# A change to a kernel

A Trainium2 kernel in raw Bass. Each change is traced through the code before it is run; then its result is given, and at the end why.

## The inputs

The reference program's inputs, by name, type and shape:

~~~text
x: float32 [4, 512, 256]
ctx_1024: float32 [4, 512, 256]
L0_xattn_Wq: float32 [256, 256]
L0_xattn_bq: float32 [256]
L0_xattn_Wk: float32 [256, 256]
L0_xattn_bk: float32 [256]
L0_xattn_Wv: float32 [256, 256]
L0_xattn_bv: float32 [256]
L0_xattn_Wo: float32 [256, 256]
L0_xattn_bo: float32 [256]
L0_ffn_norm_w: float32 [256]
L0_ffn_wq: float32 [256, 2048]
L0_ffn_keys: float32 [8, 64, 2, 128]
L0_ffn_expert_down: float32 [4096, 256]
L0_ffn_expert_up: float32 [4096, 256]
~~~

## The kernel

This version passes the check below. Parts that the changes do not touch are left out, as marked.

~~~python
import numpy as np
import concourse.bass as bass
from concourse import mybir
from contextlib import ExitStack
F32 = mybir.dt.float32
BF16 = mybir.dt.bfloat16
I32 = mybir.dt.int32
U32 = mybir.dt.uint32
ALU = mybir.AluOpType
ACT = mybir.ActivationFunctionType
AX = mybir.AxisListType
B, S, D = 4, 512, 256
NT = B * S
P = 128
KD = D // P
H, DK = 16, 16
HG = 4
NG = B * H // HG
TB = S // P
NSLOT = 6
QPART = (0, 0, 1, 1, 0, 2)
KPART = (0, 1, 0, 1, 2, 0)
SK = NSLOT * DK
MR = 2
EPS = 1e-5
FH, NK, TOPK = 8, 64, 16
NE = NK * NK
HP = FH * 2
JL = NE // P
TILES = NT // P
CH = 2
TC = CH * P
TK = 16
BPT = P // TK
PAIR = 2
TP = TK // PAIR
ROWS = [TOPK // (a + 1) for a in range(TOPK)]
NC = sum(ROWS)
SEGS = []
for _a, _n in enumerate(ROWS):
    if SEGS and SEGS[-1][2] == _n:
        SEGS[-1] = (SEGS[-1][0], SEGS[-1][1] + 1, _n, SEGS[-1][3])
    else:
        SEGS.append((_a, 1, _n, sum(ROWS[:_a])))
GONE = float(np.float32(-3.0e38))
PBITS, LOW = 25, 7
class Arena:
    def __init__(self, tensor, words):
        self.tensor, self.words, self.at = tensor, words, 0
    def take(self, words, dt=F32):
        a = self.at
        self.at += (words + 7) // 8 * 8
        assert self.at <= self.words, self.at
        v = self.tensor[:, a:a + words]
        return v if dt == F32 else v.bitcast(dt)
def build(nc, x, ctx_in, Wq, bq, Wk, bk, Wv, bv, Wo, bo, norm_w, wq, keys, down, up, out):
    ctx = ExitStack()
    with ctx:
        def sem(name):
            return ctx.enter_context(nc.semaphore(name))
        parts_d = nc.dram_tensor("parts_d", (B, 2, 3, D, S), BF16, kind="Internal").ap()
        mrow_d = nc.dram_tensor("mrow_d", (NG, MR * HG, S), BF16, kind="Internal").ap()
        x1_d = nc.dram_tensor("x1_d", (NT, D), F32, kind="Internal").ap()
        xn_d = nc.dram_tensor("xn_d", (P, KD, NT + P), F32, kind="Internal").ap()
        downT_d = nc.dram_tensor("downT_d", (P, KD, JL, P), F32, kind="Internal").ap()
        tok_d = nc.dram_tensor("tok_d", (TILES * P, 5 * P), BF16, kind="Internal").ap()
        WORDS = 53200
        mem = Arena(ctx.enter_context(nc.sbuf_tensor("mem", [P, WORDS], F32)), WORDS)
        psum = [ctx.enter_context(nc.psum_tensor(f"bank{i}", [P, 512], F32)) for i in range(8)]
        wqk = mem.take(KD * HP * NK).rearrange("p (k n) -> p k n", k=KD)
        identf = mem.take(P)
        identb = mem.take(P // 2, BF16)
        xs = mem.take(KD * P).rearrange("p (k t) -> p k t", k=KD)
        sim = mem.take(HP * NK)
        s16 = mem.take(HP * TOPK).rearrange("p (h c n) -> p h c n", h=FH, c=2)
        i16 = mem.take(HP * TOPK, I32).rearrange("p (h c n) -> p h c n", h=FH, c=2)
# ... lines 77 to 89 left out
        wres = mem.take(P)
        tok = mem.take(5 * P // 2, BF16).rearrange("p (c n) -> p c n", c=5)
        tokS = mem.take(5 * P // 2, BF16).rearrange("p (b c t) -> p b c t", b=BPT, c=5)
        iota = mem.take(P * PAIR // 2, BF16).rearrange("p (c t) -> p c t", c=P)
        mark = mem.at
        x_sb = [mem.take(TB * D).rearrange("p (t d) -> p t d", t=TB) for _ in range(3)]
        c_sb = [mem.take(TB * D).rearrange("p (t d) -> p t d", t=TB) for _ in range(2)]
        xn_sb = mem.take(TB * D).rearrange("p (t d) -> p t d", t=TB)
        xT = mem.take(KD * S).rearrange("p (k t) -> p k t", k=KD)
        cT = mem.take(KD * S).rearrange("p (k t) -> p k t", k=KD)
# ... lines 100 to 103 left out
        kst = [mem.take(HG * S // 2, BF16).rearrange("p (h t) -> p h t", h=HG) for _ in range(4)]
        v_sb = [mem.take(TB * H * 32).rearrange("p (t h c) -> p t h c", t=TB, h=H) for _ in range(2)]
        p_sb = [mem.take(HG * S).rearrange("p (h t) -> p h t", h=HG) for _ in range(3)]
        oT = [mem.take(S) for _ in range(2)]
        attn = mem.take(TB * D).rearrange("p (t d) -> p t d", t=TB)
        aT = mem.take(KD * S).rearrange("p (k t) -> p k t", k=KD)
        x1 = [mem.take(CH * D).rearrange("p (t d) -> p t d", t=CH) for _ in range(2)]
# ... lines 111 to 119 left out
        ones = mem.take(P)
        nmx = [mem.take(TB * HG).rearrange("p (t h) -> p t h", t=TB) for _ in range(2)]
        mres = mem.take(TB * HG).rearrange("p (t h) -> p t h", t=TB)
        mpart = [mem.take(TB * MR * HG // 2, BF16).rearrange("p (t c h) -> p t c h", t=TB, c=MR) for _ in range(2)]
        mrow = [mem.take(S // 2, BF16) for _ in range(2)]
        rden = mem.take(TB * HG).rearrange("p (t h) -> p t h", t=TB)
        st6 = mem.take(TB * 6).rearrange("p (t c) -> p t c", t=TB)
        mv = mem.take(TB * 2).rearrange("p (t c) -> p t c", t=TB)
        rstd = [mem.take(TB) for _ in range(2)]
        half = mem.take(TB)
        half_exp = mem.take(1)
        st6e = mem.take(CH * 6).rearrange("p (t c) -> p t c", t=CH)
        mve = mem.take(CH * 2).rearrange("p (t c) -> p t c", t=CH)
        chain = [mem.take(CH) for _ in range(6)]
        dn_sb = [mem.take(2 * D).rearrange("p (j d) -> p j d", j=2) for _ in range(2)]
        dT = [mem.take(KD * 2 * P).rearrange("p (k j e) -> p k j e", k=KD, j=2) for _ in range(2)]
        wq_sb = [mem.take(KD * 2 * P).rearrange("p (k n) -> p k n", k=KD) for _ in range(2)]
        ky_sb = [mem.take(2 * P).rearrange("p (c d) -> p c d", c=2) for _ in range(2)]
        wqT = mem.take(2 * KD * P).rearrange("p (c k f) -> p c k f", c=2, k=KD)
        kyT = mem.take(2 * NK).rearrange("p (c n) -> p c n", c=2)
        mem.at = mark
        downT = mem.take(KD * JL * P).rearrange("p (k j e) -> p k j e", k=KD, j=JL)
        up_sb = mem.take(JL * D).rearrange("p (j d) -> p j d", j=JL)
        coef = [mem.take(JL * TC).rearrange("p (j t) -> p j t", j=JL) for _ in range(2)]
        xm = [mem.take(KD * TC).rearrange("p (k t) -> p k t", k=KD) for _ in range(2)]
        oh = [mem.take(P * TK // 2, BF16).rearrange("p (a c t) -> p a c t", a=TP, c=P) for _ in range(2)]
        oj = [mem.take(JL * TK // 2, BF16).rearrange("p (a c t) -> p a c t", a=TP, c=JL) for _ in range(2)]
        ow = [mem.take(3 * JL * TK // 2, BF16).rearrange("p (w a c t) -> p w a c t", w=3, a=TP, c=JL)
              for _ in range(2)]
        gm = [mem.take(2 * TC).rearrange("p (j t) -> p j t", j=2) for _ in range(4)]
        tokT = [mem.take(5 * P // 2, BF16).rearrange("p (b c t) -> p b c t", b=BPT, c=5) for _ in range(4)]
        outT = mem.take(KD * TC).rearrange("p (k t) -> p k t", k=KD)
        xr = mem.take(CH * D).rearrange("p (t d) -> p t d", t=CH)
        SLOTS = NG + 5
        NA = 6
        TASKS = ([("search", h) for h in range(FH)] +  [("choose", s) for s in range(4)] +
                 [("keys", 0)] + [("extract", s) for s in range(4)])
        def spread(n_tiles, first, steps):
            n = n_tiles * len(TASKS)
            return [(first + t * (steps - first) // n, t // len(TASKS), *TASKS[t % len(TASKS)]) for t in range(n)]
        def choice_start(tile):
            return 2 * HG + 2 * tile
        choice = {}
        for _t in range(NA):
            for _s, _, _kind, _i in spread(1, 5, 32):
                choice.setdefault((choice_start(_t) + _s // 16, _s % 16), []).append((_t, _kind, _i))
        before = [(0, "xT", (0, 0)), (0, "xT", (0, 1)), (0, "cT", (0, 0)), (0, "cT", (0, 1)), (0, "proj", (0, 0)),
                  (0, "proj", (0, 1)), (0, "proj", (0, 2)), (0, "proj", (0, 3)), (0, "v", (0, 0)), (0, "v", (0, 1))]
        plan = []
        for g in range(SLOTS):
            b, r = g // HG, g % HG
            ev = []
            if 1 <= g <= NG:
                ev.append((3, "max", g - 1))
            if 3 <= g < NG + 3:
                ev.append((4, "oT", g - 3))
            if r == 0 and b + 1 < B:
                ev += [(11, "xT", (b + 1, 0)), (12, "xT", (b + 1, 1)), (13, "cT", (b + 1, 0)), (14, "cT", (b + 1, 1))]
            if r == 1 and b + 1 < B:
                ev += [(2 + 3 * n, "proj", (b + 1, n)) for n in range(4)]
            if r == 2 and b + 1 < B:
                ev += [(3, "v", (b + 1, 0)), (5, "v", (b + 1, 1))]
            if r == 2 and b >= 1:
                ev += [(8, "aT", (b - 1, 0)), (9, "aT", (b - 1, 1)), (12, "o", (b - 1, 0)), (14, "o", (b - 1, 1))]
            if r == 3 and b >= 1:
                ev += [(6, "yT", (b - 1, 0)), (8, "yT", (b - 1, 1))]
            if g % 2 == 0 and g >= choice_start(0):
                tile = (g - choice_start(0)) // 2
                if tile < NA:
                    ev += [(1, "sim", (tile, 0)), (2, "sim", (tile, 1))]
                if 1 <= tile <= NA:
                    ev.append((6, "tok", tile - 1))
            if g < JL // 2:
                ev.append((7, "down", g))
            if g < HP // 2:
                ev += [(9, "wqT", g), (10, "kyT", g), (15, "wqk", g)]
            plan.append(sorted(ev, key=lambda e: e[0]))
        order = {(n, i): e for e, (_, n, i) in enumerate(before + [e for s in plan for e in s])}
        misc_full = [sem("misc_full0"), sem("misc_full1")]
        misc_read = [sem("misc_read0"), sem("misc_read1")]
        def place(name, index):
            e = order[(name, index)]
            return e % 2, e // 2, psum[6 + e % 2]
        def wait_taken(eng, name, index):
            bank, n, _ = place(name, index)
            eng.wait_ge(misc_read[bank], n + 1)
        def wait_filled(eng, name, index):
            bank, n, ps = place(name, index)
            eng.wait_ge(misc_full[bank], n + 1)
            return ps, misc_read[bank]
        consts = sem("consts")
        w_ld = sem("w_ld")
        v_ld = sem("v_ld")
        o_ld = sem("o_ld")
        table = sem("table")
        x_ld = [sem(f"x_ld{i}") for i in range(3)]
        c_ld = [sem(f"c_ld{i}") for i in range(2)]
        ln_stat = sem("ln_stat")
        ln_rstd = sem("ln_rstd")
        ln_out = sem("ln_out")
        split = sem("split")
        split_own = sem("split_own")
        part_wr = [sem(f"part_wr{i}") for i in range(4)]
        st_ld = [sem(f"st_ld{i}") for i in range(4)]
        mr_wr = [sem(f"mr_wr{i}") for i in range(2)]
        mr_ld = [sem(f"mr_ld{i}") for i in range(4)]
        s_full = sem("s_full")
        s_max = sem("s_max")
        mp_done = sem("mp_done")
        t_full = sem("t_full")
        p_ready = sem("p_ready")
        pv_done = sem("pv_done")
# ... lines 232 to 238 left out
        x1_wr = [sem(f"x1_wr{i}") for i in range(2)]
        xn_wr = [sem(f"xn_wr{i}") for i in range(2)]
        dT_wr = [sem(f"dT_wr{i}") for i in range(2)]
        dn_ld = [sem(f"dn_ld{i}") for i in range(2)]
        wq_ld = [sem(f"wq_ld{i}") for i in range(2)]
        phase = sem("phase")
        HBN = 8
# ... lines 246 to 282 left out
        def pool_splits(b, n):
            return n // 2 if b == 0 else 4 * b + n - 2
        def parts_ready(eng, b, n):
            if b == 0 and n % 2:
                eng.wait_ge(split_own, 4 * (n // 2 + 1))
            else:
                eng.wait_ge(split, 4 * (pool_splits(b, n) + 1))
        def sim_filled(eng, tile):
            if isinstance(tile, int) and tile < NA:
                if tile >= 0:
                    wait_filled(eng, "sim", (tile, 1))
            else:
                eng.wait_ge(sim_mm, tile * 2 - (2 * NA - 2))
        def sim_taken(eng, tile):
            if isinstance(tile, int) and tile < NA:
                wait_taken(eng, "sim", (tile, 0))
                wait_taken(eng, "sim", (tile, 1))
            else:
                eng.wait_ge(sim_ev, tile * 2 - (2 * NA - 2))
        def tok_filled(eng, tile):
            if isinstance(tile, int) and tile < NA:
                if tile >= 0:
                    wait_filled(eng, "tok", tile)
            else:
                eng.wait_ge(tok_mm, tile - (NA - 1))
        OWN = [q for q in range(16) if q % 3 != 0]
        def block_weighed(eng, c):
            if isinstance(c, int) and c in OWN:
                eng.wait_ge(ow_own, OWN.index(c) + 1)
            elif isinstance(c, int) and c < 16:
                if c >= 0:
                    eng.wait_ge(ow_rdy, c + 1 - sum(o < c for o in OWN))
            else:
                eng.wait_ge(ow_rdy, c + (1 - len(OWN)))
        def product_made(eng, k, q):
            if q % 2:
                eng.wait_ge(m_pool, k * 8 + (q // 2 + 1))
            else:
                eng.wait_ge(m_rdy, k * 8 + (q // 2 + 1))
        def at_least(eng, s, value):
            if isinstance(value, int) and value <= 0:
                return
            eng.wait_ge(s, value)
        class Steps:
            def __init__(self, eng, s):
                self.eng, self.s, self.n = eng, s, 0
            def count(self, instruction):
                instruction.then_inc(self.s, 1)
                self.n += 1
                return self.n
            def after(self, n):
                self.eng.wait_ge(self.s, n)
            def all(self):
                if self.n:
                    self.after(self.n)
            def restart(self):
                if self.n:
                    self.after(self.n)
                    self.eng.sem_clear(self.s)
                    self.n = 0
        def runs(eng, run):
            run(-1, 3, NA, 4, -1)
            with eng.Fori(0, 2) as i:
                run(i * 2 + 2, 2, i * 3 + (NA + 4), 3, None)
            run(6, 1, TILES, 0, 6)
            run(7, 1, TILES, 0, 7)
            run(8, 1, TILES, 0, 8)
        def on(k, lo, hi):
            return k is None or lo <= k <= hi
        FEW = 5
        def walk(k0, n_slots, t0, n_tiles, kk0):
            tasks = spread(n_tiles, 0, 16 * n_slots)
            if kk0 == -1:
                tasks = [(16 * n // FEW if n < FEW else 16 + 32 * (n - FEW) // (len(tasks) - FEW), *tasks[n][1:])
# ... lines 357 to 376 left out
        def back(k, par, kk, q, lag):
            q -= lag
            if q >= 0:
                return k, par, kk, q
            return k - 1, 1 - par, None if kk is None else kk - 1, q + 16
        def weighing(q, tt):
            i0 = oj[q % 2].unsqueeze(1).to_broadcast([P, 3, TP, JL, PAIR])
            w = tt[:, q % BPT, 2:5, :].rearrange("p w (a t) -> p w a t", a=TP)
            return i0, w.unsqueeze(3).to_broadcast([P, 3, TP, JL, PAIR])
        block = ctx.enter_context(nc.Block())
        @block.sync
        def _(sp):
            def load_weight(n, src, done):
                sp.dma_start(w_sb[n], src.rearrange("(k p) n -> p k n", p=P)).then_inc(done, 16)
            def load_x(b):
                if b >= 3:
                    wait_taken(sp, "o", (b - 3, 1))
                sp.dma_start(x_sb[b % 3], x[b].rearrange("(t p) d -> p t d", p=P)).then_inc(x_ld[b % 3], 16)
                if b >= 2:
                    wait_taken(sp, "cT", (b - 2, 1))
                sp.dma_start(c_sb[b % 2], ctx_in[b].rearrange("(t p) d -> p t d", p=P)).then_inc(c_ld[b % 2], 16)
            def store_parts(b, n):
                parts_ready(sp, b, n)
                dst = parts_d[b, n % 2, :, (n // 2) * P:(n // 2 + 1) * P, :].rearrange("c p t -> p c t")
                sp.dma_start(dst, part[n % 2]).then_inc(part_wr[n], 16)
            def load_stacks(g):
                b, r = g // HG, g % HG
                for n in (2 * (r // 2), 2 * (r // 2) + 1):
                    sp.wait_ge(part_wr[n], 16 * (b + 1))
                if g >= 4:
                    sp.wait_ge(pv_done, 4 * (g - 3))
                for w, (dst, pick) in enumerate(((qst, QPART), (kst, KPART))):
                    for s, c in enumerate(pick):
                        src = parts_d[b, w, c, r * HG * DK:(r + 1) * HG * DK, :].rearrange("(h d) t -> d h t", d=DK)
                        sp.dma_start(dst[g % 4][s * DK:(s + 1) * DK], src).then_inc(st_ld[g % 4], 16)
            def relay_max(g):
                wait_taken(sp, "max", g)
                sp.dma_start(mrow_d[g], mrow[g % 2][0:MR * HG, :]).then_inc(mr_wr[g % 2], 16)
                sp.wait_ge(mr_wr[g % 2], 16 * (g // 2 + 1))
                sp.dma_start(qst[g % 4][SK:SK + MR], mrow_d[g].rearrange("(c h) t -> c h t", c=MR)).then_inc(mr_ld[g % 4], 16)
            def load_setup(n):
                if n < JL // 2:
                    if n >= 2:
                        wait_taken(sp, "down", n - 2)
                    src = down.rearrange("(p j) d -> p j d", j=JL)
                    sp.dma_start(dn_sb[n % 2], src[:, 2 * n:2 * n + 2, :]).then_inc(dn_ld[n % 2], 16)
                if n < HP // 2:
                    if n >= 2:
                        wait_taken(sp, "kyT", n - 2)
                    sp.dma_start(wq_sb[n % 2], wq.rearrange("(k p) n -> p k n", p=P)[:, :, n * 2 * P:(n + 1) * 2 * P])\
                      .then_inc(wq_ld[n % 2], 16)
                    sp.dma_start(ky_sb[n % 2][0:NK], keys[n]).then_inc(wq_ld[n % 2], 16)
            def store_half(b, e):
                n = 2 * b + e
                rows = slice(b * S + e * TC, b * S + (e + 1) * TC)
                sp.wait_ge(e_out, 2 * (n + 1))
                sp.dma_start(x1_d[rows, :].rearrange("(t p) d -> p t d", p=P), x1[e]).then_inc(x1_wr[e], 16)
                wait_taken(sp, "yT", (b, e))
                sp.dma_start(xn_d[:, :, rows], xnT[e]).then_inc(xn_wr[e], 16)
                if n == HBN - 1:
                    sp.dma_start(xn_d[:, :, NT:NT + P], xnT[e][:, :, TC - P:TC]).then_inc(xn_wr[e], 16)
            def load_sim_input(tile):
                if not isinstance(tile, int) or tile > 0:
                    sim_filled(sp, tile - 1)
                sp.dma_start(xs, xn_d[:, :, bass.ds(tile * P, P)]).then_inc(xs_ld, 16)
            def store_choice(tile):
                if isinstance(tile, int) and tile < NA:
                    wait_taken(sp, "tok", tile)
                else:
                    sp.wait_ge(tok_ev, tile - (NA - 1))
                sp.dma_start(tok_d[bass.ds(tile * P, P), :], tokS.rearrange("p b c t -> p (b c t)")).then_inc(tok_wr, 16)
            load_x(0)
            for n, src in enumerate((Wq, Wk)):
                load_weight(n, src, w_ld)
            for n, src in enumerate((bq, bk)):
                for k in range(KD):
                    sp.dma_start(bqk[:, n, k:k + 1], src[k * P:(k + 1) * P].rearrange("(p o) -> p o", o=1)).then_inc(w_ld, 16)
            load_weight(2, Wv, v_ld)
            load_setup(0)
            load_x(1)
            load_setup(1)
            load_weight(3, Wo, o_ld)
            sp.dma_start(bo_sb, bo.rearrange("(o n) -> o n", o=1).to_broadcast([P, D])).then_inc(o_ld, 16)
            for k in range(KD):
                sp.dma_start(bvT[:, k:k + 1], bv[k * P:(k + 1) * P].rearrange("(p o) -> p o", o=1)).then_inc(o_ld, 16)
                sp.dma_start(nw[:, k:k + 1], norm_w[k * P:(k + 1) * P].rearrange("(p o) -> p o", o=1)).then_inc(o_ld, 16)
            store_parts(0, 0)
            store_parts(0, 1)
            load_stacks(0)
            store_parts(0, 2)
            store_parts(0, 3)
            for g in range(SLOTS):
                b, r = g // HG, g % HG
                if 1 <= g <= NG:
                    relay_max(g - 1)
                if g + 1 < NG:
                    load_stacks(g + 1)
                if r == 3 and b + 2 < B:
                    load_x(b + 2)
                load_setup(g + 2)
                if r == 1 and b + 1 < B:
                    for n in range(4):
                        store_parts(b + 1, n)
                if r == 3 and b >= 1:
                    store_half(b - 1, 0)
                    store_half(b - 1, 1)
                if g < JL // 2:
                    wait_taken(sp, "down", g)
                    sp.dma_start(downT_d[:, :, 2 * g:2 * g + 2, :], dT[g % 2]).then_inc(dT_wr[g % 2], 16)
                tile = (g + 1 - choice_start(0)) // 2
                if g == choice_start(tile) - 1 and 0 <= tile < NA:
                    for e in range(2):
                        sp.wait_ge(xn_wr[e], 16 * (tile // TB + 1))
                    load_sim_input(tile)
                if g == choice_start(tile) and 1 <= tile <= NA:
                    store_choice(tile - 1)
            for s in (*x1_wr, xn_wr[0]):
                sp.wait_ge(s, 16 * B)
            sp.wait_ge(xn_wr[1], 16 * (B + 1))
            for s in dT_wr:
                sp.wait_ge(s, 16 * (JL // 4))
            sp.wait_ge(tok_wr, 16 * NA)
            sp.sem_inc(phase, 1)
            sp.wait_ge(phase, 5)
            def load_choice(tile, r):
                if isinstance(tile, int):
                    block_weighed(sp, (tile - 3) * BPT - 1)
                    block_weighed(sp, (tile - 3) * BPT - 2)
                    at_least(sp, oh_rdy, (tile - 3) * BPT * 2)
                sp.wait_ge(tok_wr, (tile + 1) * 16)
                sp.dma_start(tokT[r].rearrange("p b c t -> p (b c t)"), tok_d[bass.ds(tile * P, P), :]).then_inc(tokT_ld[r], 16)
            load_choice(0, 0)
            load_sim_input(NA)
            load_choice(1, 1)
            JQ = JL // 4
            for i in range(4):
                sp.dma_start(downT[:, :, i * JQ:(i + 1) * JQ, :], downT_d[:, :, i * JQ:(i + 1) * JQ, :]).then_inc(dt_ld[i], 16)
            for i in range(4):
                src = up.rearrange("(p j) d -> p j d", j=JL)[:, i * JQ:(i + 1) * JQ, :]
                sp.dma_start(up_sb[:, i * JQ:(i + 1) * JQ, :], src).then_inc(up_ld[i], 16)
            def run(*where):
                for q, k, par, kk, now in walk(*where):
                    if q == 0 and on(kk, 1, 8):
                        at_least(sp, out_wr, (k - 1) * 16)
                        sp.dma_start(xr, x1_d[bass.ds((k - 1) * TC, TC), :].rearrange("(t p) d -> p t d", p=P))\
                          .then_inc(xr_ld, 16)
                    if q == 2 and on(kk, -1, 6):
                        at_least(sp, g_mm, k * 16)
                        sp.dma_start(xm[1 - par], xn_d[:, :, bass.ds((k + 1) * TC, TC)]).then_inc(xm_ld[1 - par], 16)
                    for tile in now["turn"]:
                        store_choice(tile)
                    for tile in now["fetch"]:
                        load_sim_input(tile)
                    if q == 6 and on(kk, 1, 8):
                        sp.wait_ge(fin_add, k)
# ... lines 532 to 540 left out
        def _(pool):
# ... lines 542 to 555 left out
            def each_segment(o, first, second):
                heads = o.shape[1]
                for a, rows, n, at in SEGS:
                    i0 = first[:, :, a:a + rows].unsqueeze(3).to_broadcast([P, heads, rows, n])
                    i1 = second[:, :, 0:n].unsqueeze(2).to_broadcast([P, heads, rows, n])
                    to = o[:, :, at:at + rows * n].rearrange("p h (a b) -> p h a b", a=rows)
                    if rows == 1:
                        to, i0, i1 = to[:, :, 0, :], i0[:, :, 0, :], i1[:, :, 0, :]
                    yield to, i0, i1
            HH = FH // 2
            def candidates(u, half):
                heads = slice(half * HH, (half + 1) * HH)
                at_least(pool, st1, u * FH + (half + 1) * HH)
                if half == 0:
                    at_least(pool, key, u)
                for to, i0, i1 in each_segment(cand[:, heads], s16[:, heads, 0, :], s16[:, heads, 1, :]):
                    nc.gpsimd.tensor_tensor(to, i0, i1, ALU.add).then_inc(cnd, 1)
            def expert_numbers(u):
                if isinstance(u, int) and u == 0:
                    pool.wait_ge(pcd, 1)
                    pool.wait_ge(econst, 5)
                at_least(pool, key, u)
                steps.all()
                n0 = steps.count(nc.gpsimd.tensor_tensor(iw, i16, place_of.unsqueeze(1).unsqueeze(3)
                                                         .to_broadcast([P, FH, 2, TOPK]), ALU.mult))
                steps.after(n0)
                for to, i0, i1 in each_segment(cidx, iw[:, :, 0, :], iw[:, :, 1, :]):
                    nc.gpsimd.tensor_tensor(to, i0, i1, ALU.add).then_inc(cix, 1)
            def weight_parts(v):
                w, c = wpos, tok
                pool.wait_ge(dec_w, v + 1)
                tok_filled(pool, v - 1)
# ... lines 588 to 599 left out
            def first_rstd(b):
                pool.wait_ge(ln_stat, 8 * (b + 1))
                nc.gpsimd.tensor_scalar(rstd[0], mv[:, :, 1], EPS, None, ALU.add).then_inc(ln_rstd, 1)
                pool.wait_ge(ln_rstd, 2 * b + 1)
                nc.gpsimd.tensor_tensor(rstd[1], rstd[0], half, ALU.pow).then_inc(ln_rstd, 1)
# ... lines 605 to 636 left out
            def shift_x(b):
                if b == 0:
                    pool.wait_ge(o_ld, 6 * 16)
                pool.wait_ge(ln_out, 4 * (b + 1))
                nc.gpsimd.tensor_tensor(x_sb[b % 3], x_sb[b % 3], bo_sb.unsqueeze(1).to_broadcast([P, TB, D]), ALU.add)\
                  .then_inc(x_bo, 1)
            first_rstd(0)
# ... lines 644 to 656 left out
            for g in range(SLOTS):
                b, r = g // HG, g % HG
                tile = (g - choice_start(0)) // 2
                begins = g == choice_start(tile) and 0 <= tile < NA
                ends = g == choice_start(tile) + 1 and 0 <= tile < NA
                if r == 0 and b + 1 < B:
                    first_rstd(b + 1)
# ... lines 664 to 682 left out
            def weigh(c, par, q):
                pool.wait_ge(oh_rdy, c * 2 + 1)
                at_least(pool, c_mm, c - 1)
                i0, i1 = weighing(q, tokT[2 * (1 - par) + q // BPT])
                nc.gpsimd.tensor_tensor(ow[q % 2], i0, i1, ALU.mult).then_inc(ow_rdy, 1)
            def weigh_hidden(k, par, q):
                pool.wait_ge(g_act, k * 16 + (q + 1))
                if q == 1:
                    pool.wait_ge(c_ev, (k + 1) * 16)
                nc.gpsimd.tensor_tensor(gm[q % 4], gm[q % 4], coef[par][:, 2 * q:2 * q + 2, :], ALU.mult)\
                  .then_inc(m_pool, 1)
# ... lines 694 to 711 left out
        def _(act):
            act.wait_ge(consts, 2)
            nc.scalar.activation(half_exp, ones[:, 0:1], ACT.Exp).then_inc(table, 1)
            def take(name, index):
# ... lines 716 to 745 left out
                elif name == "aT":
# ... lines 747 to 752 left out
                    i.then_inc(done, 1)
                elif name == "yT":
                    b, e = index
                    if b == 0 and e == 0:
                        act.wait_ge(o_ld, 6 * 16)
                    if b >= 1:
                        act.wait_ge(xn_wr[e], 16 * b)
                    src = ps[:, :].rearrange("p (k t) -> p k t", k=KD)
                    for c in range(KD):
                        i = nc.scalar.activation(xnT[e][:, c, :], src[:, c, :], ACT.Copy, scale=nw[:, c:c + 1])
                    i.then_inc(done, 1)
                elif name == "down":
# ... lines 765 to 767 left out
                    nc.scalar.copy(dT[index % 2], src).then_inc(done, 1)
                elif name == "sim":
                    tile, n = index
                    if tile and n == 0:
                        act.wait_ge(st1, FH * tile)
                    nc.scalar.copy(sim[:, n * 512:(n + 1) * 512], ps[:, :]).then_inc(done, 1)
                elif name == "tok":
                    if index:
                        act.wait_ge(tok_wr, 16 * index)
                    nc.scalar.copy(tokS, ps[:, 0:5 * P // 2].bitcast(BF16).rearrange("p (c b t) -> p b c t", c=5, b=BPT))\
                      .then_inc(done, 1)
                elif name == "wqT":
                    if index >= 1:
                        wait_taken(act, "wqk", index - 1)
                    nc.scalar.copy(wqT, ps[:, :].rearrange("p (c k f) -> p c k f", c=2, k=KD)).then_inc(done, 1)
                elif name == "kyT":
                    nc.scalar.copy(kyT, ps[:, 0:2 * NK].rearrange("p (c n) -> p c n", c=2)).then_inc(done, 1)
                elif name == "wqk":
                    src = ps[:, 0:KD * 2 * NK].rearrange("p (k n) -> p k n", k=KD)
                    nc.scalar.copy(wqk[:, :, index * 2 * NK:(index + 1) * 2 * NK], src).then_inc(done, 1)
                else:
                    raise ValueError(name)
            def probabilities(g, i):
                n = 16 * g + i
                quad, hh = 4 * g + i // HG, i % HG
                act.wait_ge(t_full, n + 1)
                if quad >= 3 and hh == 0:
                    act.wait_ge(pv_done, quad - 2)
                if quad == 2 and hh == 0:
                    act.wait_ge(iconst, 2)
                nc.scalar.activation(p_sb[quad % 3][:, hh, :], psum[3 + n % 2][:, :], ACT.Exp, scale=DK ** -0.5)\
                  .then_inc(p_ready, 1)
            for _, name, index in before:
                take(name, index)
            for g in range(SLOTS):
                for i in range(16):
# ... lines 804 to 811 left out
                    for _, name, index in [e for e in plan[g] if e[0] == i]:
                        take(name, index)
            wait_taken(act, "yT", (B - 1, 1))
            act.sem_inc(phase, 1)
            act.wait_ge(phase, 5)
            def take_sim(tile, n):
                act.wait_ge(sim_mm, tile * 2 - (2 * NA - 1 - n))
                if n == 0:
                    at_least(act, st1, tile * FH)
                nc.scalar.copy(sim[:, n * 512:(n + 1) * 512], psum[0][:, :]).then_inc(sim_ev, 1)
            def take_tok(tile):
                tok_filled(act, tile)
                act.wait_ge(tok_wr, tile * 16)
                nc.scalar.copy(tokS, psum[1][:, 0:5 * P // 2].bitcast(BF16).rearrange("p (c b t) -> p b c t", c=5, b=BPT))\
                  .then_inc(tok_ev, 1)
            def gelu(g, q):
                act.wait_ge(g_mm, g + 1)
                bank = psum[4 + q % 2][:, :]
                if q % 2:
                    at_least(act, o_mm, g - 3)
                    nc.scalar.activation(gm[q % 4], bank.rearrange("p (j t) -> p j t", j=2), ACT.Gelu).then_inc(g_act, 1)
                else:
                    nc.scalar.activation(bank, bank, ACT.Gelu).then_inc(g_act, 1)
            def take_coef(k, par, q):
                act.wait_ge(c_mm, (k + 1) * 16 + (q + 1))
                if q == 0:
                    at_least(act, m_rdy, k * 8)
                    at_least(act, m_pool, k * 8)
                src = psum[2 + q % 2][:, :].rearrange("p (t j) -> p j t", j=JL)
                nc.scalar.copy(coef[1 - par][:, :, q * TK:(q + 1) * TK], src).then_inc(c_ev, 1)
            def take_out(k):
                act.wait_ge(o_mm, k * 16)
                nc.scalar.copy(outT, psum[6][:, :].rearrange("p (k t) -> p k t", k=KD)).then_inc(ot_ev, 1)
            take_sim(NA, 0)
            take_sim(NA, 1)
            def run(*where):
                for q, k, par, kk, now in walk(*where):
# ... lines 849 to 861 left out
        def _(dve):
            def first_norm(b):
                xb = x_sb[b % 3]
                dve.wait_ge(x_ld[b % 3], 16 * (b // 3 + 1))
                for t in range(TB):
                    nc.vector.bn_stats(st6[:, t, :], xb[:, t, :]).then_inc(ln_stat, 1)
                if b:
                    dve.wait_ge(ln_rstd, 2 * b)
                for t in range(TB):
                    dve.wait_ge(ln_stat, 8 * b + t + 1)
                    nc.vector.bn_aggr(mv[:, t, :], st6[:, t, :]).then_inc(ln_stat, 1)
            def first_norm_apply(b):
                dve.wait_ge(ln_rstd, 2 * (b + 1))
                dve.wait_ge(ln_stat, 8 * (b + 1))
                if b:
                    wait_filled(dve, "xT", (b - 1, 1))
                for t in range(TB):
                    nc.vector.tensor_scalar(xn_sb[:, t, :], x_sb[b % 3][:, t, :], mv[:, t, 0:1], rstd[1][:, t:t + 1],
                                            ALU.subtract, ALU.mult).then_inc(ln_out, 1)
            def max_parts(g):
                m, n = mpart[g % 2], nmx[g % 2]
                dve.wait_ge(s_max, 16 * (g + 1))
                if g >= 2:
                    wait_filled(dve, "max", g - 2)
                nc.vector.tensor_copy(m[:, :, 0, :], n).then_inc(mp_done, 1)
                dve.wait_ge(mp_done, 3 * g + 1)
                nc.vector.tensor_tensor(mres, n, m[:, :, 0, :], ALU.subtract).then_inc(mp_done, 1)
                dve.wait_ge(mp_done, 3 * g + 2)
                nc.vector.tensor_copy(m[:, :, 1, :], mres).then_inc(mp_done, 1)
            def normalise(g):
                ps, done = wait_filled(dve, "oT", g)
                if g >= 4 and g % 4 == 0:
                    wait_filled(dve, "aT", (g // 4 - 1, 1))
                v = ps[:, :].rearrange("p (t h c) -> p t h c", t=TB, h=HG)
                if g:
                    wait_taken(dve, "oT", g - 1)
# ... lines 898 to 900 left out
                o = attn[:, :, r * HG * DK:(r + 1) * HG * DK].rearrange("p t (h c) -> p t h c", h=HG)
                nc.vector.tensor_tensor(o, v[:, :, :, 0:DK], rden.unsqueeze(3).to_broadcast([P, TB, HG, DK]), ALU.mult)\
                  .then_inc(done, 1)
            def residual(b, e):
# ... lines 905 to 919 left out
            def second_norm(b, e):
                n = 2 * b + e
                if n == 0:
                    dve.wait_ge(split_own, 8)
                dve.wait_ge(e_fin, n + 1)
                dve.wait_ge(e_stat, 4 * (n + 1))
                if b:
                    wait_filled(dve, "yT", (b - 1, e))
                for t in range(CH):
                    nc.vector.tensor_scalar(y_sb[e][:, t, :], x1[e][:, t, :], mve[:, t, 0:1], chain[5][:, t:t + 1],
                                            ALU.subtract, ALU.mult).then_inc(e_out, 1)
            dve.wait_ge(econst, 5)
            nc.vector.tensor_scalar(pcode, pcode, PBITS, None, ALU.logical_shift_left).then_inc(pcd, 1)
            def bits(ap):
                return ap.bitcast(I32)
            steps = Steps(dve, dve_step)
            def search(tile, h):
# ... lines 937 to 940 left out
                s, i = s16, i16.bitcast(U32)
                src = [sim[:, (2 * h + c) * NK:(2 * h + c + 1) * NK] for c in range(2)]
                top = [steps.count(nc.vector.max(s[:, h, c, 0:8], src[c])) for c in range(2)]
                for c in range(2):
# ... lines 945 to 948 left out
                for c in range(2):
                    steps.after(cut[c])
                    top.append(steps.count(nc.vector.max(s[:, h, c, 8:16], left[c])))
                steps.after(top[0])
                steps.count(nc.vector.max_index(i[:, h, 0, 8:16], s[:, h, 0, 8:16], left[0]))
                steps.after(top[1])
                nc.vector.max_index(i[:, h, 1, 8:16], s[:, h, 1, 8:16], left[1]).then_inc(st1, 1)
            def choose(v, s):
# ... lines 957 to 962 left out
                for n, h in enumerate(hs):
                    steps.after(a[n])
                    b.append(steps.count(nc.vector.match_replace(c1[:, h, :], best[:, h, 0:8], cand[:, h, :], GONE)))
                c = []
                for n, h in enumerate(hs):
                    steps.after(b[n])
                    c.append(steps.count(nc.vector.max(best[:, h, 8:16], c1[:, h, :])))
                for n, h in enumerate(hs):
                    steps.after(c[n])
                    steps.count(nc.vector.match_replace(c1[:, h, :], best[:, h, 8:16], c1[:, h, :], GONE))
            def make_keys(v):
                c, w, ik = bits(cand), bits(wkey), bits(ikey)
                dve.wait_ge(cix, v * len(SEGS) + len(SEGS))
                steps.all()
                steps.count(nc.vector.scalar_tensor_tensor(taken, c1, GONE, pcode.bitcast(F32), ALU.is_equal, ALU.mult))
                low = steps.count(nc.vector.scalar_tensor_tensor(ik, c, (1 << LOW) - 1, cidx, ALU.bitwise_and,
                                                                 ALU.bitwise_or))
                steps.after(low)
                nc.vector.scalar_tensor_tensor(w, c, LOW, bits(taken), ALU.logical_shift_right, ALU.bitwise_or).then_inc(key, 1)
                dve.wait_ge(key, v + 1)
                steps.count(nc.vector.tensor_tensor(ik, ik, bits(taken), ALU.bitwise_or))
            def extract(s):
                if s == 0:
                    steps.all()
                both = [(k, o, h) for h in (2 * s, 2 * s + 1) for k, o in ((wkey, kA), (ikey, kB))]
                a = [steps.count(nc.vector.max(o[:, h, 0:8], k[:, h, :])) for k, o, h in both]
                b = []
                for n, (k, o, h) in enumerate(both):
                    steps.after(a[n])
                    b.append(steps.count(nc.vector.match_replace(k[:, h, :], o[:, h, 0:8], k[:, h, :], 0.0)))
                for n, (k, o, h) in enumerate(both):
                    steps.after(b[n])
                    steps.count(nc.vector.max(o[:, h, 8:16], k[:, h, :]))
            def decode(v):
# ... lines 997 to 1008 left out
                steps.after(el)
                steps.count(nc.vector.tensor_copy(tok[:, 0, :], eH))
                nc.vector.tensor_copy(tok[:, 1, :], eL).then_inc(dec, 1)
            def choose_experts(tile, kind, i):
                if kind == "search":
# ... lines 1014 to 1024 left out
            def split_first(n):
                f, c, done = proj[n % 2], part[n % 2], 4 * (n // 2)
                wait_taken(dve, "proj", (0, n))
                if n >= 2:
                    dve.wait_ge(part_wr[n - 2], 16)
                nc.vector.tensor_copy(c[:, 0, :], f).then_inc(split_own, 1)
                dve.wait_ge(split_own, done + 1)
                nc.vector.tensor_tensor(rest_own, f, c[:, 0, :], ALU.subtract).then_inc(split_own, 1)
                dve.wait_ge(split_own, done + 2)
                nc.vector.tensor_copy(c[:, 1, :], rest_own).then_inc(split_own, 1)
                dve.wait_ge(split_own, done + 3)
                nc.vector.tensor_tensor(c[:, 2, :], rest_own, c[:, 1, :], ALU.subtract).then_inc(split_own, 1)
# ... lines 1037 to 1040 left out
            for g in range(SLOTS):
                b, r = g // HG, g % HG
                for i in range(16):
                    if i == 0 and 1 <= g <= NG:
                        max_parts(g - 1)
                    if g < NG:
                        n = 16 * g + i
                        dve.wait_ge(s_full, n + 1)
                        nc.vector.tensor_reduce(nmx[g % 2][:, i % TB, i // TB:i // TB + 1], psum[n % 3][:, :], AX.X,
                                                ALU.max, negate=True).then_inc(s_max, 1)
                    if i == 3 and r == 0 and b + 1 < B:
# ... lines 1052 to 1089 left out
            def weigh_hidden(k, par, q):
                dve.wait_ge(g_act, k * 16 + (q + 1))
                if q == 0:
                    dve.wait_ge(c_ev, (k + 1) * 16)
                at_least(dve, o_mm, k * 16 + (q - 3))
                nc.vector.tensor_tensor(gm[q % 4], psum[4 + q % 2][:, :].rearrange("p (j t) -> p j t", j=2),
                                        coef[par][:, 2 * q:2 * q + 2, :], ALU.mult).then_inc(m_rdy, 1)
            def add_residual(k):
                dve.wait_ge(fin_mm, k)
                dve.wait_ge(xr_ld, k * 16)
                nc.vector.tensor_tensor(xr, psum[1][:, :].rearrange("p (t d) -> p t d", t=CH), xr, ALU.add)\
                  .then_inc(fin_add, 1)
            def run(*where):
                for q, k, par, kk, now in walk(*where):
                    k1, p1, kk1, q1 = back(k, par, kk, q, 1)
                    if on(kk, -1, 6):
                        one_hots(k, par, kk, q)
                    if on(kk1, 0, 7) and q1 % 2 == 0:
                        weigh_hidden(k1, p1, q1)
                    for task in now["tasks"]:
                        choose_experts(*task)
                    if q == 4 and on(kk, 1, 8):
                        add_residual(k)
                steps.restart()
# ... lines 1114 to 1116 left out
        def _(pe):
            def mm(o, l, r, first=True, last=True):
                return nc.tensor.matmul(o, l, r, start=first, stop=last)
            def turn(o, i, ident):
                return nc.tensor.transpose(o, i, ident)
            def event(name, index):
# ... lines 1123 to 1206 left out
                elif name == "wqk":
                    wait_taken(pe, "wqT", index)
                    wait_taken(pe, "kyT", index)
                    for k in range(KD):
                        for c in range(2):
                            last = mm(ps[:, (k * 2 + c) * NK:(k * 2 + c + 1) * NK], wqT[:, c, k, :], kyT[:, c, :])
                elif name == "sim":
                    tile, n = index
                    if tile == 0 and n == 0:
                        wait_taken(pe, "wqk", HP // 2 - 1)
                    if n == 0:
                        pe.wait_ge(xs_ld, 16 * (tile + 1))
# ... lines 1219 to 1227 left out
            def scores(g, i):
                n = 16 * g + i
                if i == 0:
                    pe.wait_ge(st_ld[g % 4], 2 * NSLOT * 16 * (g // 4 + 1))
                if n >= 3:
                    pe.wait_ge(s_max, n - 2)
                hh, t = i // TB, i % TB
                mm(psum[n % 3][:, :], qst[g % 4][0:SK, hh, t * P:(t + 1) * P], kst[g % 4][0:SK, hh, :]).then_inc(s_full, 1)
            def turned_scores(g, i):
                n = 16 * g + i
                if i == 0:
                    pe.wait_ge(mr_ld[g % 4], 16 * (g // 4 + 1))
                if n >= 2:
                    pe.wait_ge(p_ready, n - 1)
                t, hh = i // HG, i % HG
                mm(psum[3 + n % 2][:, :], kst[g % 4][0:SK + MR, hh, t * P:(t + 1) * P], qst[g % 4][0:SK + MR, hh, :])\
                    .then_inc(t_full, 1)
# ... lines 1245 to 1261 left out
            for g in range(SLOTS):
                for i in range(16):
# ... lines 1264 to 1270 left out
                    if i % 4 == 1 and 0 <= quad < 4 * NG:
                        values(quad)
            wait_filled(pe, "yT", (B - 1, 1))
            pe.sem_inc(phase, 1)
            pe.wait_ge(phase, 5)
            def similarities(tile, n):
                if n == 0:
                    pe.wait_ge(xs_ld, tile * 16 + 16)
                at_least(pe, sim_ev, tile * 2 + (n - 2 * NA))
                for k in range(KD):
                    last = mm(psum[0][:, :], xs[:, k, :], wqk[:, k, n * 512:(n + 1) * 512], k == 0, k == KD - 1)
                last.then_inc(sim_mm, 1)
            def turn_numbers(tile, k, q):
                pe.wait_ge(dec, tile + 1)
                pe.wait_ge(wsp, tile + 1)
                at_least(pe, tok_ev, tile - NA)
                at_least(pe, fin_add, k - 1 if q <= 3 else k)
                psb = psum[1][:, 0:5 * P // 2].bitcast(BF16)
                for c in range(5):
                    last = turn(psb[:, c * P:(c + 1) * P], tok[:, c, :], identb)
                last.then_inc(tok_mm, 1)
            def coefficients(k, q):
                c = (k + 1) * 16 + q
                pe.wait_ge(oh_rdy, c * 2 + 2)
                block_weighed(pe, c)
                at_least(pe, c_ev, c - 1)
                for t in range(TK):
                    for w in range(3):
                        a, e = t // PAIR, t % PAIR
                        last = mm(psum[2 + q % 2][:, t * JL:(t + 1) * JL], oh[q % 2][:, a, :, e], ow[q % 2][:, w, a, :, e],
                                  w == 0, w == 2)
                last.then_inc(c_mm, 1)
# ... lines 1303 to 1316 left out
            def output(k, kk, q):
                if kk == 0 and q % 4 == 0:
                    pe.wait_ge(up_ld[q // 4], 16)
                if q == 0:
                    at_least(pe, ot_ev, k)
                product_made(pe, k, q)
                for j in range(2):
                    for c in range(KD):
                        last = mm(psum[6][:, c * TC:(c + 1) * TC], up_sb[:, 2 * q + j, c * P:(c + 1) * P], gm[q % 4][:, j, :],
                                  q == 0 and j == 0 and c == 0, q == 15 and j == 1 and c == KD - 1)
                last.then_inc(o_mm, 1)
            def turn_output(k, turned):
                pe.wait_ge(ot_ev, k)
                at_least(pe, tok_ev, turned - (NA - 1))
                at_least(pe, fin_add, k - 1)
                for t in range(CH):
                    for c in range(KD):
                        last = turn(psum[1][:, t * D + c * P:t * D + (c + 1) * P], outT[:, c, t * P:(t + 1) * P], identf)
                last.then_inc(fin_mm, 1)
# ... lines 1336 to 1354 left out
_INS = ["x", "ctx_1024", "L0_xattn_Wq", "L0_xattn_bq", "L0_xattn_Wk", "L0_xattn_bk", "L0_xattn_Wv", "L0_xattn_bv",
        "L0_xattn_Wo", "L0_xattn_bo", "L0_ffn_norm_w", "L0_ffn_wq", "L0_ffn_keys", "L0_ffn_expert_down",
        "L0_ffn_expert_up"]
def kernel(**inputs):
# ... lines 1359 to 1362 left out
    for name in _INS:
        a = np.ascontiguousarray(inputs[name])
        arrays[f"in_{name}"] = a
        args.append(nc.dram_tensor(f"in_{name}", a.shape, mybir.dt.from_np(a.dtype), kind="ExternalInput").ap())
    out = nc.dram_tensor("out_0", (B, S, D), F32, kind="ExternalOutput").ap()
# ... lines 1368 to 1371 left out
~~~

## The check

Each version is built for the chip and then run in the instruction-level simulator with its race detector on. The run must end, and the outputs must be finite and agree with the reference within bounds. A version can fail by a data race, a semaphore race, a deadlock, NaN or inf, wrong values, a read of memory that it has not written, or a refusal by the build. The simulator fills memory that was never written with NaN and refuses most reads of bytes that still belong to an earlier tile.

## Change 1, to the kernel above

~~~diff
--- before.py
+++ after.py
@@ -159,10 +159,12 @@
             return [(first + t * (steps - first) // n, t // len(TASKS), *TASKS[t % len(TASKS)]) for t in range(n)]
         def choice_start(tile):
             return 2 * HG + 2 * tile
+        AHEAD = 6
         choice = {}
         for _t in range(NA):
-            for _s, _, _kind, _i in spread(1, 5, 32):
-                choice.setdefault((choice_start(_t) + _s // 16, _s % 16), []).append((_t, _kind, _i))
+            for _s, _, _kind, _i in spread(1, 4, 32):
+                _at = 16 * choice_start(_t) - AHEAD + _s
+                choice.setdefault((_at // 16, _at % 16), []).append((_t, _kind, _i))
         before = [(0, "xT", (0, 0)), (0, "xT", (0, 1)), (0, "cT", (0, 0)), (0, "cT", (0, 1)), (0, "proj", (0, 0)),
                   (0, "proj", (0, 1)), (0, "proj", (0, 2)), (0, "proj", (0, 3)), (0, "v", (0, 0)), (0, "v", (0, 1))]
         plan = []
@@ -182,13 +184,12 @@
             if r == 2 and b >= 1:
                 ev += [(8, "aT", (b - 1, 0)), (9, "aT", (b - 1, 1)), (12, "o", (b - 1, 0)), (14, "o", (b - 1, 1))]
             if r == 3 and b >= 1:
-                ev += [(6, "yT", (b - 1, 0)), (8, "yT", (b - 1, 1))]
-            if g % 2 == 0 and g >= choice_start(0):
-                tile = (g - choice_start(0)) // 2
-                if tile < NA:
-                    ev += [(1, "sim", (tile, 0)), (2, "sim", (tile, 1))]
-                if 1 <= tile <= NA:
-                    ev.append((6, "tok", tile - 1))
+                ev += [(3, "yT", (b - 1, 0)), (5, "yT", (b - 1, 1))]
+            tile = (g + 1 - choice_start(0)) // 2
+            if g == choice_start(tile) - 1 and 0 <= tile < NA:
+                ev += [(17 - AHEAD, "sim", (tile, 0)), (18 - AHEAD, "sim", (tile, 1))]
+            if g == choice_start(tile) and 1 <= tile <= NA:
+                ev.append((0, "tok", tile - 1))
             if g < JL // 2:
                 ev.append((7, "down", g))
             if g < HP // 2:
~~~

### Trace

1. The diff, hunk by hunk.
   - Hunk 1a adds `AHEAD = 6`.
   - Hunk 1b changes the `choice` table: `spread(1, 5, 32)` becomes `spread(1, 4, 32)`, shifted by -6 steps. It touches the (slot, step) at which the Vector queue runs search, choose, keys and extract for tiles 0 to 5.
   - Hunk 2a moves "yT" in slots with r == 3 from steps 6 and 8 to 3 and 5.
   - Hunk 2b moves "sim" from steps 1 and 2 of slot `choice_start(tile)` to steps 11 and 12 of the slot before.
   - Hunk 2c moves "tok" from step 6 to step 0 of its slot.
   - Through `order` and `place`, hunk 2 also renumbers the banks (psum[6], psum[7]) and the counts of `misc_full` and `misc_read`.

2. Constants. B = 4, HG = 4, and NG = 4·16/4 = 16, so SLOTS = 21. HP = FH·2 = 16, so HP // 2 = 8. JL = 4096/128 = 32, so JL // 2 = 16. `choice_start(t)` = 8 + 2t.

3. The `choice` table. There are 8 + 4 + 1 + 4 = 17 tasks.
   - New start: 4 + t·28//17 - 6. For tile 0, searches sit at offsets -2, -1, 1, 2, 4, 6, 7, 9 from slot 8.
   - Choose sits at 11, 12, 14, 16, keys at 17, and extract at 19, 21, 22, 24.
   - Tile 0 therefore runs from slot 7 step 14 to slot 9 step 8, and tile 1 starts at slot 9 step 14.
   - The middle tile 3 runs from slot 13 step 14 to slot 15 step 8. The last tile 5 ends at slot 19 step 8.
   - Tiles do not interleave on the Vector queue, so the count of `steps` keeps its order. All keys are inside slots 0 to 20.

4. Which slots the new event conditions select. `tile = (g + 1 - choice_start(0)) // 2`.
   - For g = 5, tile is -1 and `0 <= tile` rejects it. For g = 7, tile is 0 and 7 == 8 - 1, so sim(0, ·) lands in slot 7.
   - For g = 9, tile is 1. For g = 17, tile is 5. For g = 19, tile is 6 and `tile < NA` rejects it.
   - "tok": g = 10 gives tok 0 and g = 20 gives tok 5. Each of the six tiles gets its events exactly once, so no key of `order` is lost or repeated.

5. yT in slot 7. The events of step 3 are "max" 6, then yT(0, 0), in append order because `sorted` is stable. oT 4 follows at step 4, and yT(0, 1) at step 5. The transposes need `second_norm` of the Vector queue. Its step is in the left-out part of that loop, so whether it precedes step 3 cannot be settled from printed lines. The question stays open and carries no weight.

6. Can the input of sim(0, 0) arrive by slot 7 step 11? The sync queue in slot 7 does `relay_max(6)` (step 3), `load_stacks(8)`, `load_x(3)`, `load_setup(9)` (waits down 7 at step 7), the two `store_half` calls (yT at steps 3 and 5), the down 7 store (down 7, step 7), then `load_sim_input(0)`. Each event it waits on is before step 11. The load is late but not circular through these events.

7. The other wait of sim(0, 0). The tensor queue's branch reads:
   `if tile == 0 and n == 0:` / `wait_taken(pe, "wqk", HP // 2 - 1)`.
   With HP // 2 = 8 this waits for wqk 7 to be taken. When is wqk 7 made? The plan has `if g < HP // 2:` / `ev += [(9, "wqT", g), (10, "kyT", g), (15, "wqk", g)]`. For g = 7 that places wqk 7 at slot 7, step 15. Before the change sim(0, 0) was at slot 8 step 1, after it. Now it is at slot 7 step 17 - 6 = 11, before it.

8. Slot 7 after sorting, as the tensor and scalar queues see it: 3 max 6, 3 yT(0,0), 4 oT 4, 5 yT(0,1), 7 down 7, 9 wqT 7, 10 kyT 7, 11 sim(0,0), 12 sim(0,1), 15 wqk 7. If sim(0,0) has index e, sim(0,1) has e + 1 and wqk 7 has e + 2. So wqk 7 has the same bank as sim(0,0), and its count n is one higher.

9. The wait in numbers. `wait_taken` asks `misc_read[bank] >= n + 1`, where n = (e + 2) // 2 = e // 2 + 1. So the tensor queue waits for e // 2 + 2 reads of that bank. Events with index below e on that bank number e // 2, giving at most e // 2 reads. The missing two are the read of sim(0,0), which the tensor queue has not yet filled, and the read of wqk 7, which it fills later. Both lie behind the wait in its own instruction stream.

10. Could another engine raise the count? `misc_read` is incremented by takers of events (`i.then_inc(done, 1)`, `nc.scalar.copy(...).then_inc(done, 1)`, and the Vector queue's `.then_inc(done, 1)` in `normalise`), once per event filled. `take` of wqk 7 copies into wqk from the bank only once it is filled, and the filler is the stalled tensor queue. No printed line adds a spare increment, and the overview page of the Trainium skill says each engine has its own instruction stream and program counter, so the later matmul cannot pass the wait.

11. What then stops. The tensor queue issues no scores past about step 11 of slot 7, so the Vector queue waits on `s_full`. The scalar queue waits on `misc_full` for sim(0,0), and the sync queue goes on to `relay_max(7)`, waiting for "max" 7 of slot 8. Nothing breaks the ring.

12. Remaining places, briefly. In slot 9, `store_parts(3, 3)` precedes `load_sim_input(1)` on the sync queue and needs proj(3, 3), which is at the same step 11 as sim(1, 0). Append order puts proj first, but the order of the tensor queue's left-out loop lines matters, so this stays open. The overwrite of `sim` by tile 1 is closed by `act.wait_ge(st1, FH * tile)`, and that of `xs` by `sim_filled(sp, tile - 1)`. "tok" at step 0 overwrites `tokS` behind `act.wait_ge(tok_wr, 16 * index)`. No shape changes, and an event's operands change only in which of psum[6] and psum[7] they use, so no engine rule is touched.

13. Weighing. The wait of sim(0,0) on wqk 7, which the same queue issues four steps later, is certain on every schedule and comes in slot 7. The open points of steps 5 and 12 are only possible and would also be stalls. No earlier race or refusal follows from the printed lines, since the changes before it only move events. The forecast is a deadlock in the run.

Verdict before the run: it deadlocks (chance of passing: 3 in 100).

### Result

The version deadlocked.

~~~text
DeadlockException: Deadlock detected!
simulate(): machine quiescent with 23 timeline(s) still parked — deadlock:
  core 0 I-10545: parked on SemWait { wait: SyncWait { sync_type: semaphore, id: 103, ant_name: Some("misc_read1"), wait_mode: sem_ge_imm, wait_value: Some(41), wait_reg: None }, receive_overhead_ns: 12 }
  core 0 I-2720: parked on SemWait { wait: SyncWait { sync_type: semaphore, id: 136, ant_name: Some("t_full"), wait_mode: sem_ge_imm, wait_value: Some(92), wait_reg: None }, receive_overhead_ns: 8 }
  core 0 I-327: parked on SemWait { wait: SyncWait { sync_type: semaphore, id: 102, ant_name: Some("misc_read0"), wait_mode: sem_ge_imm, wait_value: Some(42), wait_reg: None }, receive_overhead_ns: 0 }
[cut]
~~~

## Trying a fix

Steps 7 to 9 found it: sim(0, 0), event 79, awaits wqk 7, event 81, hence `misc_read1` 41. `misc_read0` 42 is max 7; `t_full` 92 parks the scalar queue before step 11's takes. wqk must precede sim; slot 9's sim likely needs proj(3, 3) taken earlier. The message is cut.

~~~diff
--- before.py
+++ after.py
@@ -160,5 +160,5 @@
         def choice_start(tile):
             return 2 * HG + 2 * tile
-        AHEAD = 6
+        AHEAD = 5
         choice = {}
         for _t in range(NA):
@@ -194,5 +194,5 @@
                 ev.append((7, "down", g))
             if g < HP // 2:
-                ev += [(9, "wqT", g), (10, "kyT", g), (15, "wqk", g)]
+                ev += [(9, "wqT", g), (10, "kyT", g), (11, "wqk", g)]
             plan.append(sorted(ev, key=lambda e: e[0]))
         order = {(n, i): e for e, (_, n, i) in enumerate(before + [e for s in plan for e in s])}
~~~

wqk 7 now comes at step 11, after kyT 7 at step 10, and sim(0, 0) at step 12, so the awaited read can finish. In slot 9 proj(3, 3) can be taken at step 11 before sim(1, 0) waits for its load. Events on a bank still follow earlier reads. The main risk is the left-out Pool order: splits ahead of expert numbers could hold the earlier keys in another ring. A pass is more likely than not. Chance of passing: 70 in 100.

The patched version passed the check.

The run confirms that the cycle is gone. The patch cures it by restoring the order that sim(0, 0) waits for. It gives up one of the six steps of `AHEAD`, so sim and the Vector tasks start one step later than the change asked. The slot 9 reason rests on left-out lines; neither hunk was tested alone, and the feared Pool order did not stop this run. The patched version was not run on a chip.

## Why change 1 failed

A queue does not pass a wait of its own, so a wait for the read of an event that the same queue fills later can never end unless something else raises the count, and no printed line does. Before the change, sim (0, 0) stood at step 1 of slot 8, after wqk 7 at step 15 of slot 7; the change put it at step 11 of slot 7, ahead of wqk 7. The Trainium skill's hang guide counts unsatisfiable semaphore waits among causes of hangs, so a chip would hang too (not run).

The trace in hindsight. Steps 7 to 9 decided it.

Step 11 is false in "The scalar queue waits on `misc_full` for sim(0,0)": the message shows a wait on `t_full`, which among the printed lines only `probabilities` makes, so the queue was likely parked ahead of that take. Its claim about the sync queue and "max" 7 fits the message.

Steps 5 and 12 rested on left-out lines. The first run settles slot 7 for step 5: the tensor queue got past its yT events. Step 12's doubt about slot 9, with proj(3, 3) and sim(1, 0) both at step 11, was never reached. In the patched version sim(1, 0) stands one step later, and `load_sim_input(1)` still follows `store_parts(3, 3)`; the pass shows that this order works there and leaves the shared step untested.

To carry over. When a change moves an event in a hand-written schedule, list the waits that its branch makes and the waits that others make on it. What the waiting queue itself must fill has to come earlier in that queue, and what another queue supplies must not depend on anything behind the wait.
